# A change to a kernel

A Trainium2 kernel in raw Bass. Each change is traced through the code before it is run; then its result is given, and at the end why.

## The inputs

From the reference program:

~~~python
kernel_name = 'mk_macaron_d2_jaxref_r8_a08d59'
~~~

The reference program's inputs, by name, type and shape:

~~~text
L0_attn_x: float32 [8, 256, 256]
L0_attn_W_in: float32 [1024, 256]
L0_attn_conv_w: float32 [512, 4]
L0_attn_conv_b: float32 [512]
L0_attn_Wx: float32 [160, 512]
L0_attn_dt_ln_w: float32 [128]
L0_attn_b_ln_w: float32 [16]
L0_attn_c_ln_w: float32 [16]
L0_attn_Wdt: float32 [512, 128]
L0_attn_dt_bias: float32 [512]
L0_attn_A: float32 [512, 16]
L0_attn_D: float32 [512]
L0_attn_Wout: float32 [256, 512]
L0_ffn_gate_w: float32 [16, 256]
L0_ffn_w13: float32 [16, 352, 256]
L0_ffn_w2: float32 [16, 256, 176]
L0_ffn_sw13: float32 [704, 256]
L0_ffn_sw2: float32 [256, 352]
L1_attn_Wq: float32 [256, 256]
L1_attn_bq: float32 [256]
L1_attn_Wk: float32 [256, 256]
L1_attn_bk: float32 [256]
L1_attn_Wv: float32 [256, 256]
L1_attn_bv: float32 [256]
L1_attn_Wo: float32 [256, 256]
L1_attn_bo: float32 [256]
L1_ffn_SU_ug: float32 [256]
L1_ffn_SU_dp: float32 [1024]
L1_ffn_Wscale_ug: float32 [2048]
L1_ffn_Wscale_dp: float32 [256]
L1_ffn_W_up: float32 [1024, 256]
L1_ffn_W_gate: float32 [1024, 256]
L1_ffn_W_down: float32 [256, 1024]
~~~

## The kernel

This version passes the check below. Parts that the changes do not touch are left out, as marked.

~~~python
from contextlib import ExitStack
import numpy as np
import concourse.bass as bass
from concourse import mybir
F32 = mybir.dt.float32
F32R = mybir.dt.float32r
ALU = mybir.AluOpType
ACT = mybir.ActivationFunctionType
AX_X = mybir.AxisListType.X
P = 128
BATCH, SEQ, HID = 8, 256, 256
TOK = BATCH * SEQ
TILES = TOK // P
CHUNK = 512
NCH = TOK // CHUNK
KB = HID // P
EPS = 1e-5
NEXP, TOPK, EINT = 16, 6, 176
FEAT = NEXP * EINT + 2 * EINT
MOE_TILES = -(-FEAT // P)
MOE_G = 5
ONES_ROW = NEXP
INTER = 1024
FFN_TILES = INTER // P
# ... lines 25 to 27 left out
HEADS, HD = 16, 16
HSLOT = 32
HGRP = P // HSLOT
NGRP = HEADS // HGRP
MASKED = -1e30
class Sem:
    def __init__(self, k, name, per=0, credit=0, passes=0, total=0):
        self.per, key = per, k.kind + name
        if key in k.used:
            self.sem, self.base = k.used[key]
        else:
            self.sem, self.base = k.ctx.enter_context(k.nc.semaphore(key)), credit
            if credit:
                k.credits.append(self)
        k.used[key] = self.sem, self.base + (total or passes * per)
    def wait(self, eng, count, it=0):
        v = it * self.per + (count + self.base)
        if isinstance(v, int) and v <= 0:
            return
        eng.wait_ge(self.sem, v)
    def __rmatmul__(self, ins):
        ins.then_inc(self.sem, 1)
        return ins
class Kern:
    def __init__(self, nc, ctx):
        self.nc, self.ctx, self.kind, self.credits, self.used = nc, ctx, "", [], {}
        self.base = 20480
        self.psum = ctx.enter_context(nc.psum_tensor("psum", [P, 8, 512], F32))
        self.X = self.keep("X", [P, TILES, HID])
        self.xH = self.keep("xnT_hi", [P, KB, TOK], F32R)
        self.xL = self.keep("xnT_lo", [P, KB, TOK], F32R)
        self.acc_at = self.base
        self.accT = self.keep("accT", [P, KB, TOK])
        self.gate = self.keep("gate_table", [64, TOK], F32R)
        self.ident = self.keep("ident", [P, P])
        self.xst = self.keep("x_stage", [P, 2, 2, HID])
        self.st6 = self.keep("bn6", [P, 2, 2, 6])
        self.mv = self.keep("mean_var", [P, 2, 2, 2])
        self.rs = self.keep("rstd", [P, 2, 2])
        self.half = self.keep("minus_half", [P, 16])
        self.gw = self.keep("gate_w_raw", [P, KB, NEXP])
        self.gwp = self.keep("gate_w_parts", [P, KB, 2 * NEXP], F32R)
        self.lgT = self.keep("logitsT_parts", [2 * NEXP, CHUNK])
        self.fold = self.keep("add_parts", [2 * NEXP, NEXP])
        self.lg = self.keep("logits", [P, TILES, NEXP])
        self.ex = self.keep("exps", [P, TILES, NEXP])
        self.mx = self.keep("top8", [P, TILES, 8])
        self.rest = self.keep("not_chosen", [P, TILES, NEXP])
        self.red = self.keep("row_stats", [P, TILES])
        self.red2 = self.keep("row_stats2", [P, TILES])
        self.s_const = Sem(self, "const")
        self.s_init = Sem(self, "init")
        self.s_half = Sem(self, "half")
        self.s_own = Sem(self, "own")
        self.arena = self.base
    def own(self, e):
        e.sem_inc(self.s_own.sem, 1)
    def at(self, name, shape, dt, off):
        return self.nc.alloc_sbuf_tensor_at(name, list(shape), dt, offset=off)
# ... lines 87 to 90 left out
class Arena:
    def __init__(self, k, tag):
        self.k, self.tag, self.off = k, tag, k.arena
    def new(self, name, shape, dt=F32, over=None):
        off = self.off if over is None else over
        t = self.k.at(self.tag + name, shape, dt, off)
        end = off + -(-4 * int(np.prod(shape[1:])) // 32) * 32
        if over is None:
            self.off = end
        return t
def three(e, out, wH, wL, xH, xL, start, stop):
    e.matmul(out, wH, xH, start=start, stop=False)
    e.matmul(out, wH, xL, start=False, stop=False)
    return e.matmul(out, wL, xH, start=False, stop=stop)
class Tail:
    def __init__(self, k, tag, entry=False, last=False, route=False):
        self.k, self.entry, self.last, self.route = k, entry, last, route
        k.kind = "tail_"
        self.src_ready = None
        self.src = None
        if not entry:
            self.s_back = Sem(k, "back", 2, passes=NCH)
            self.s_add = Sem(k, "add", 2, credit=1, passes=NCH)
        if last:
            self.s_store = Sem(k, "store")
            return
        self.s_st = Sem(k, "bnst", 4, passes=NCH)
        self.s_ag = Sem(k, "bnag", 4, passes=NCH)
        self.s_ve = Sem(k, "vareps", 2, passes=NCH)
        self.s_rs = Sem(k, "rstd", 2, passes=NCH)
        self.s_xs = Sem(k, "xs", 2, passes=NCH)
        self.s_fw = Sem(k, "fw", 2, passes=NCH)
        self.s_xH = Sem(k, "xH", 2, credit=1, passes=NCH)
        self.s_xL = Sem(k, "xL", 2, credit=1, passes=NCH)
        if entry:
            self.s_in = [Sem(k, f"in{c}") for c in range(NCH)]
        if route:
            self.n = NCH if entry else 1
            self.r_lgT = Sem(k, "r_lgT", 1, passes=NCH)
            self.r_lgTs = Sem(k, "r_lgTs", 1, passes=NCH)
            self.r_lg = Sem(k, "r_lg", 1, passes=NCH)
            self.r_v = Sem(k, "r_v", 8 + 8 * self.n, passes=NCH // self.n)
            self.r_ex = Sem(k, "r_ex", 1, passes=NCH // self.n)
# ... lines 134 to 139 stand in the diff
        self.s_xH.wait(e, 2, c)
        self.s_xL.wait(e, 2, c)
        if self.route:
            self.r_cH.wait(e, 1, c)
            self.r_cL.wait(e, 1, c)
    def idle(self, e, c):
# ... lines 146 to 149 left out
        if self.route:
            self.r_cH.wait(e, 0, c)
            self.r_cL.wait(e, 0, c)
    def pe(self, e, c, slot):
        k, p = self.k, slot // 2
        if slot in (0, 2) and not self.entry:
            if slot == 0:
# ... lines 157 to 167 left out
        if slot in (1, 3) and not self.last:
# ... lines 169 to 184 left out
        if slot in (1, 3) and not self.last:
# ... lines 186 to 228 left out
    def choose(self, e, c, bank):
# ... lines 230 to 232 left out
        def step(ins, wait=True):
# ... lines 234 to 237 left out
        over = red.unsqueeze(2).broadcast_to([P, t, NEXP])
# ... lines 239 to 266 left out
    def sync(self, e):
        for c in range(NCH):
            self.s_add.wait(e, 2, c)
            e.dma_start(self.out[c * CHUNK:(c + 1) * CHUNK, :].rearrange("(n p) f -> p n f", p=P),
                        self.k.X[:, 4 * c:4 * c + 4, :]).then_inc(self.s_store.sem, 16)
        e.wait_ge(self.s_store.sem, 16 * NCH)
    def pool(self, e, c, slot):
        if slot in (0, 2) and not self.last:
# ... lines 275 to 280 left out
    def add(self, e, c, p):
        rows = self.k.X[:, bass.ds(c * 4 + 2 * p, 2), :]
# ... lines 283 to 310 left out
    def low(self, e, c, p):
# ... lines 312 to 316 left out
        e.tensor_tensor(k.xL[:, :, cols], self.bank(p).rearrange("p (k t) -> p k t", k=KB),
                        k.xH[:, :, cols].bitcast(F32), ALU.subtract) @ self.s_xL
    def dve(self, e, c, slot):
        p = slot // 2
        if slot in (0, 2):
# ... lines 322 to 324 left out
        if slot in (1, 3):
            self.low(e, c, p)
        if slot == 5:
            self.choose(e, c, self.bank())
        if slot == 6:
# ... lines 330 to 337 stand in the diff
        S = NCH * G
        self.S = S
        self.s_raw = [Sem(k, f"raw{i}", 32 if rows is not None else 16, passes=groups) for i in range(G)]
        self.s_wH = Sem(k, "wH", G, passes=groups)
        self.s_wL = Sem(k, "wL", G, passes=groups)
        self.s_gu = Sem(k, "gu", S, passes=groups)
        self.s_cb = Sem(k, "cb", S, passes=groups)
        self.s_dn = Sem(k, "dn", S, credit=G, passes=groups)
        self.s_silu = Sem(k, "silu", S, passes=groups)
        self.s_hH = Sem(k, "hH", S, passes=groups)
        self.s_t = Sem(k, "t", S, credit=2, passes=groups)
        self.s_h = Sem(k, "h", S, passes=groups) if rows is not None else None
        self.s_hL = Sem(k, "hL", S, credit=2, passes=groups)
        self.s_acc = Sem(k, "acc", 4, credit=1, passes=groups)
        self.s_zero = Sem(k, "zero", total=1)
# ... lines 353 to 367 stand in the diff
        if not last:
            with e.Fori(0, self.NG - 1) as g:
                for s in range(1, self.S):
                    step(g, s, False)
                step(g + 1, 0, False)
        for s in range(1, self.S):
            step(self.NG - 1, s, True)
    def tails(self, fn, e, s, late=0):
# ... lines 376 to 396 stand in the diff
                for t in range(self.G):
                    self.s_wH.wait(e, t + 1, g)
                    self.s_wL.wait(e, t + 1, g)
                    nxt = g * self.G + (self.G + t)
                    e.dma_start(self.raw[:, t, :], self.pack[bass.ds(nxt, 1), :, :].rearrange("o p n -> (o p) n")).then_inc(self.s_raw[t].sem, 16)
                    if self.rows is not None:
                        e.dma_start(self.raws[:, t, :], self.rows[bass.ds(nxt, 1), :, :].rearrange("o p n -> (o p) n")).then_inc(self.s_raw[t].sem, 16)
        if self.tail.last:
            self.tail.sync(e)
# ... lines 406 to 412 stand in the diff
            for slot in (0, 2):
                self.tail.pool(e, c, slot)
# ... lines 415 to 420 stand in the diff
        self.s_t.wait(e, s - 1, g)
        cols = slice(c * CHUNK, (c + 1) * CHUNK)
        for half in range(2):
            for kb in range(KB):
                w = slice((half * KB + kb) * P, (half * KB + kb + 1) * P)
                m = three(e, k.psum[:, b + half, :], self.wH[:, t, w], self.wL[:, t, w],
                          k.xH[:, kb, cols], k.xL[:, kb, cols], kb == 0, kb == KB - 1)
        m @ self.s_gu
    def cb(self, e, g, s):
        if self.rows is None:
            return
        c, t = divmod(s, self.G)
        e.matmul(self.k.psum[:, 4, :], self.rw[:, t, :], self.k.gate[:, c * CHUNK:(c + 1) * CHUNK],
                 start=True, stop=True) @ self.s_cb
    def down(self, e, g, s):
        c, t = divmod(s, self.G)
# ... lines 437 to 440 left out
        for ob in range(KB):
            w = slice(2 * KB * P + ob * P, 2 * KB * P + (ob + 1) * P)
            m = three(e, self.k.psum[:, 5 + ob, :], self.wH[:, t, w], self.wL[:, t, w],
# ... lines 444 to 454 stand in the diff
            elif not last:
                self.gu(e, g + 1, 0)
            self.down(e, g, s)
            if s + 1 < self.S:
                self.cb(e, g, s + 1)
            elif not last:
                self.cb(e, g + 1, 0)
            if last:
# ... lines 463 to 468 stand in the diff
        e.activation(self.wH[:, t, :], self.raw[:, t, :], ACT.Copy) @ self.s_wH
    def split_lo(self, e, g, t):
        if self.rows is not None:
            self.s_raw[t].wait(e, self.s_raw[t].per, g)
            self.s_dn.wait(e, t + 1 - self.G, g)
            e.tensor_copy(self.rw[:, t, :], self.raws[:, t, :])
        self.s_wH.wait(e, t + 1, g)
        e.tensor_tensor(self.wL[:, t, :], self.raw[:, t, :], self.wH[:, t, :].bitcast(F32),
                        ALU.subtract) @ self.s_wL
    def splits(self, fn, e, g, s, last):
        if s < self.G - 1:
            fn(e, g, s + 1)
        elif s == self.S - 1 and not last:
# ... lines 482 to 488 stand in the diff
            self.s_gu.wait(e, s + 1, g)
            self.s_hL.wait(e, s - 1, g)
            e.activation(self.hb[:, b, :], self.k.psum[:, 2 * b, :], ACT.Silu) @ self.s_silu
            (self.s_h or self.s_t).wait(e, s + 1, g)
            self.s_dn.wait(e, s - 1, g)
            e.activation(self.hH[:, b, :], self.hb[:, b, :], ACT.Copy) @ self.s_hH
# ... lines 495 to 505 stand in the diff
            cols = slice(c * CHUNK, (c + 1) * CHUNK)
            e.scalar_tensor_tensor(k.accT[:, :, cols], k.psum[:, 5:5 + KB, :], 0.5,
                                   k.accT[:, :, cols], ALU.mult, ALU.add) @ self.s_acc
        def step(g, s, last):
            b, (c, t) = s % 2, divmod(s, self.G)
            tail = self.tail if last and c and t < 5 else None
            self.splits(self.split_lo, e, g, s, last)
# ... lines 513 to 529 left out
            self.s_dn.wait(e, s - 1, g)
            e.tensor_tensor(self.hL[:, b, :], self.hb[:, b, :], self.hH[:, b, :].bitcast(F32),
                            ALU.subtract) @ self.s_hL
            if tail and t in (1, 3):
                tail.stats(e, c - 1, t // 2)
            if tail and t in (2, 4):
                tail.low(e, c - 1, t // 2 - 1)
# ... lines 537 to 543 stand in the diff
    def wait(self, eng, count, c):
        self.sem.wait(eng, self.shift + c + count)
class Entry:
# ... lines 547 to 549 left out
    def __init__(self, k, x, tail, prep):
        self.k, self.x, self.tail, self.prep = k, x, tail, prep
    def sync(self, e):
        for c in range(NCH):
            e.dma_start(self.k.X[:, 4 * c:4 * c + 4, :],
                        self.x[c * CHUNK:(c + 1) * CHUNK, :].rearrange("(n p) f -> p n f", p=P)
                        ).then_inc(self.tail.s_in[c].sem, 16)
    def tensor(self, e):
        t, ps = self.tail, self.k.psum
        def route(c):
# ... lines 560 to 602 left out
class Scan:
    def __init__(self, k, tag, ins, before, tail):
        self.k, self.ins, self.before, self.tail = k, ins, before, tail
# ... lines 606 to 648 left out
        self.s_o = Sem(k, "o", 1)
        self.s_fin = Sem(k, "fin", 1)
        self.s_v = Sem(k, "v", 14)
        self.s_load = Sem(k, "load")
        self.s_wh, self.s_wl = Sem(k, "wh"), Sem(k, "wl")
        self.s_one = Sem(k, "one")
        tail.src_ready, tail.src = self.s_fin, lambda c: self.fin
        a = Arena(k, tag)
        new = a.new
        self.wcols = [KB * 2 * IN, IB * XP, IN, IB * HID]
        total = sum(self.wcols)
        self.wH, self.wL = new("w_hi", [P, total], F32R), new("w_lo", [P, total], F32R)
        self.u = new("u", [P, IB, CHUNK])
        self.sg = new("silu_gate", [P, IB, CHUNK])
        at = a.off
# ... lines 664 to 666 left out
        at = a.off
        self.dA = new("decay", [P, 2, IB, CHUNK])
        small = Arena(k, tag)
        small.off = at
# ... lines 671 to 675 left out
        assert small.off <= a.off
        at = a.off
        self.st = [new(f"state{i}", [P, IB, CHUNK]) for i in range(self.NBUF)]
        self.raw = new("w_raw", [P, total], over=at)
        self.Bs = new("B_all", [P, 2, CHUNK])
        self.bc = new("BC", [64, CHUNK], F32R)
        self.fin = new("out", [P, KB, CHUNK], over=at + 3 * 4 * IB * CHUNK)
        self.cw, self.cb = new("conv_w", [P, IB, KCONV]), new("conv_b", [P, IB])
        self.lnw = [new("dt_ln", [P, 1]), new("bc_ln", [2 * NST, 1])]
        self.mean = [new("mean_ts", [P, P]), new("mean_bc", [2 * NST, 2 * NST])]
        self.eps = new("eps", [P, 1])
        self.dtb, self.A, self.D = new("dt_bias", [P, IB]), new("A", [P, IB, NST]), new("D", [P, IB])
# ... lines 688 to 693 stand in the diff
    NBUF = 4
    NORM = (RANK, 2 * NST)
    def weight(self, n, cols):
# ... lines 697 to 703 stand in the diff
        pre(0, lambda a, b: None)
        with e.Fori(0, NCH - 1) as c:
# ... lines 706 to 714 stand in the diff
            e.dma_start(self.raw[:, at:at + n], i[w]).then_inc(self.s_load.sem, 16)
            at += n
        for dst, name in ((self.cw, "conv_w"), (self.cb, "conv_b"), (self.lnw[0], "dt_ln"),
# ... lines 718 to 723 stand in the diff
        k = self.k
        self.before.ready(e, NCH - 1)
        e.memset(self.mean[0][:], 1.0 / RANK) @ self.s_one
        e.memset(self.eps[:], EPS) @ self.s_one
        def pre(c, tail):
# ... lines 729 to 736 left out
            e.memset(self.dA[:].rearrange("p a b (s t) -> p (a b s) t", t=SEQ)[:, :, 0], 0.0) @ self.s_dz
# ... lines 738 to 743 left out
        def main(c, more):
# ... lines 745 to 750 left out
                                self.Bs[:, n % 2, :].unsqueeze(1).broadcast_to([P, IB, CHUNK]),
                                ALU.mult) @ self.s_m1
# ... lines 753 to 761 stand in the diff
                w = self.weight(0, slice(kb * 2 * IN + m * P, kb * 2 * IN + (m + 1) * P))
                x = three(e, ps[:, bank, :], *w, k.xH[:, kb, cols], k.xL[:, kb, cols], kb == 0, kb == KB - 1)
            x @ self.s_in
        def x_proj(c, ib, rows=(0, 1)):
            self.s_ul.wait(e, ib + 1, c)
            for i in rows:
                a, n = ((0, RANK), (RANK, 2 * NST))[i]
                w = self.weight(1, slice(ib * XP + a, ib * XP + a + n))
# ... lines 770 to 777 left out
        def pre(c, tail):
# ... lines 779 to 814 left out
        def main(c, more):
# ... lines 816 to 836 left out
            for ib in range(IB):
                self.s_yl.wait(e, ib + 1, c)
                for ob in range(KB):
                    w = self.weight(3, slice(ib * HID + ob * P, ib * HID + (ob + 1) * P))
                    x = three(e, ps[:, 4 + ob, :], *w, self.uH[:, ib, :], self.uL[:, ib, :],
                              ib == 0, ib == IB - 1)
                if ib == IB - 1:
# ... lines 844 to 857 stand in the diff
            e.activation(self.u[:, m, :], self.u[:, m, :], ACT.Silu) @ self.s_u
            self.s_u.wait(e, m + 1, c)
            e.activation(self.uH[:, m, :], self.u[:, m, :], ACT.Copy) @ self.s_uh
# ... lines 861 to 863 left out
        def conv_in(c, m):
# ... lines 865 to 867 left out
            e.activation(self.hpad[:, m, :, KCONV - 1:], ps[:, m, :].rearrange("p (s t) -> p s t", s=2),
                         ACT.Copy) @ self.s_hp
            e.activation(self.u[:, m, :], ps[:, m, :], ACT.Identity, bias=self.cb[:, m:m + 1],
                         scale=self.cw[:, m, KCONV - 1:KCONV]) @ self.s_cv
        def pre(c, tail):
# ... lines 873 to 919 left out
        def main(c, more):
# ... lines 921 to 934 left out
            for m in range(IB):
                self.s_yg.wait(e, m + 1, c)
                e.activation(self.uH[:, m, :], self.u[:, m, :], ACT.Copy) @ self.s_yh
                if more and m:
                    conv_in(c + 1, m - 1)
            self.s_o.wait(e, 1, c)
            e.activation(self.fin[:], ps[:, 4:6, :], ACT.Copy) @ self.s_fin
            if more:
# ... lines 943 to 957 stand in the diff
                            ALU.subtract) @ sem
        def conv(c, m):
# ... lines 960 to 962 left out
            for tap in range(KCONV - 1):
                last = tap == KCONV - 2
                e.scalar_tensor_tensor(um, self.hpad[:, m, :, tap:tap + SEQ], self.cw[:, m, tap:tap + 1],
# ... lines 966 to 968 left out
        def pre(c, tail):
# ... lines 970 to 1011 left out
        def main(c, more):
# ... lines 1013 to 1017 left out
            for n in range(NST):
                st, cb = self.st[n % self.NBUF], ps[:, 5 + 2 * (n % 2), :]
# ... lines 1020 to 1026 left out
                if n < NST - 1:
                    e.tensor_tensor(st[:], st[:], cb.unsqueeze(1).broadcast_to([P, IB, CHUNK]),
                                    ALU.mult) @ self.s_z
                else:
                    for m in range(IB):
                        e.tensor_tensor(st[:, m, :], st[:, m, :], cb, ALU.mult) @ self.s_zb
            for m in range(IB):
# ... lines 1034 to 1036 left out
                self.s_v.wait(e, 10 + m + 1, c)
                e.tensor_tensor(self.u[:, m, :], self.u[:, m, :], self.sg[:, m, :], ALU.mult) @ self.s_yg
# ... lines 1039 to 1045 stand in the diff
        self.k, self.ins, self.before, self.tail = k, ins, before, tail
        k.kind = tag
        U = self.UNITS
        self.s_in = Sem(k, "in", 8)
        self.s_q = Sem(k, "q", 4)
        self.s_k = Sem(k, "k", 4)
        self.s_vT = Sem(k, "vT", 2)
        self.s_vTs = Sem(k, "vTs", 2)
        self.s_vt = Sem(k, "vt", 1)
        self.s_v = Sem(k, "v", 2)
        self.s_S = Sem(k, "S", U)
        self.s_max = Sem(k, "max", U)
        self.s_nm = Sem(k, "nm", U)
        self.s_exp = Sem(k, "exp", U)
        self.s_T = Sem(k, "T", U)
        self.s_pt = Sem(k, "pt", U)
        self.s_pv = Sem(k, "pv", U)
        self.s_rec = Sem(k, "rec", U)
        self.s_pn = Sem(k, "pn", U)
        self.s_oH = Sem(k, "oH", 4)
        self.s_oL = Sem(k, "oL", 4)
        self.s_o = Sem(k, "o", 1)
        self.s_fin = Sem(k, "fin", 1)
# ... lines 1069 to 1096 stand in the diff
            at += n
# ... lines 1098 to 1103 stand in the diff
        self.before.ready(e, NCH - 1)
        e.memset(self.v[:], 0.0) @ self.s_vz
        self.run(e, lambda c, tail: tail(0, 4), lambda c, more: None, self.tail.pool)
    @staticmethod
    def unit(u):
        b, i = divmod(u, 8)
        r, gg = i % HGRP, i // HGRP
# ... lines 1111 to 1117 stand in the diff
            s = 2 * (u % 2)
            if u >= 2:
                self.s_exp.wait(e, u - 1, c)
            for j in range(2):
                n = (j + 1) * P
                for x, (h, g) in enumerate(heads):
                    e.matmul(ps[:, s + j, x * n:(x + 1) * n],
                             self.q[r:r + HSLOT, g, b * SEQ + j * P:b * SEQ + (j + 1) * P],
                             self.kk[r:r + HSLOT, g, b * SEQ:b * SEQ + n], start=True, stop=False)
                    m = e.matmul(ps[:, s + j, (x + 1) * n - P:(x + 1) * n], self.one[:], self.mask[:],
# ... lines 1128 to 1151 left out
        def project(c, which, block, bank, sem):
# ... lines 1153 to 1157 left out
            x @ sem
# ... lines 1159 to 1165 left out
        def pre(c, tail):
# ... lines 1167 to 1184 left out
        def main(c, more):
# ... lines 1186 to 1201 left out
            for ob in range(KB):
                for g in range(NGRP):
                    w = self.weight(3, slice(g * HID + ob * P, g * HID + (ob + 1) * P))
                    x = three(e, ps[:, 4 + ob, :], *w, self.oH[:, g, :], self.oL[:, g, :],
                              g == 0, g == NGRP - 1)
# ... lines 1207 to 1220 stand in the diff
            s = 2 * (u % 2)
            self.s_nm.wait(e, u + 1, c)
            if u >= 3:
                self.s_T.wait(e, u - 2, c)
            for x in range(2):
                e.activation(self.p0[:, u % 3, x, :], ps[:, s, x * P:(x + 1) * P], ACT.Exp,
                             bias=self.nm[:, u % 3, x:x + 1], accum_out=self.sums[:, u % 3, x:x + 1])
                m = e.activation(self.p1[:, u % 3, x, :], ps[:, s + 1, x * SEQ:(x + 1) * SEQ], ACT.Exp,
# ... lines 1229 to 1231 left out
        def out_hi(c, n):
            b, gg = divmod(n, 2)
            self.s_pv.wait(e, 4 * n + 4, c)
            e.activation(self.oH[:, 2 * gg:2 * gg + 2, b * SEQ:(b + 1) * SEQ],
                         ps[:, 6 + gg, :].rearrange("p (x t) -> p x t", x=2), ACT.Copy) @ self.s_oH
# ... lines 1237 to 1241 left out
        def pre(c, tail):
            tail(0, 2)
            for ob in range(KB):
                self.s_vT.wait(e, ob + 1, c)
                e.activation(self.vT[:, ob, :], ps[:, 3 + ob, :], ACT.Identity, bias=self.bv[:, ob:ob + 1]) @ self.s_vTs
# ... lines 1247 to 1249 left out
            for j in range(2):
                e.activation(self.v[:, 2 * j:2 * j + 2, :, 0:HD],
                             ps[:, 5 + j, :].rearrange("p (a h d) -> p a h d", a=2, d=HD), ACT.Copy) @ self.s_v
        def main(c, more):
# ... lines 1254 to 1260 left out
            self.s_o.wait(e, 1, c)
            for ob in range(KB):
                m = e.activation(self.fin[:, ob, :], ps[:, 4 + ob, :], ACT.Identity, bias=self.bo[:, ob:ob + 1])
            m @ self.s_fin
# ... lines 1265 to 1280 stand in the diff
            if u >= 3:
                self.s_exp.wait(e, u - 2, c)
# ... lines 1283 to 1287 left out
        def divide(c, u):
# ... lines 1289 to 1291 left out
            for x in range(2):
                for p, at in ((self.p0, x), (self.p1, 2 + x)):
                    m = e.tensor_scalar(p[:, u % 3, x, :], p[:, u % 3, x, :],
                                        self.rec[:, u % 3, at:at + 1], None, ALU.mult)
# ... lines 1296 to 1303 left out
        def out_lo(c, n):
            b, gg = divmod(n, 2)
            self.s_oH.wait(e, n + 1, c)
            at = (slice(None), slice(2 * gg, 2 * gg + 2), slice(b * SEQ, (b + 1) * SEQ))
            e.tensor_tensor(self.oL[at], ps[:, 6 + gg, :].rearrange("p (x t) -> p x t", x=2),
                            self.oH[at].bitcast(F32), ALU.subtract) @ self.s_oL
        def pre(c, tail):
            tail(0, 1)
            for g in range(NGRP):
                self.s_in.wait(e, NGRP + g + 1, c)
                bank = (6, 0, 1, 2)[g]
                e.scalar_tensor_tensor(self.kk[:, g, :].rearrange("p (s t) -> p s t", s=2),
                                       ps[:, bank, :].rearrange("p (s t) -> p s t", s=2),
                                       self.bk[:, g:g + 1],
                                       self.pat[:, g, :].unsqueeze(1).broadcast_to([P, 2, SEQ]),
# ... lines 1319 to 1322 left out
        def main(c, more):
# ... lines 1324 to 1326 left out
            for u in range(self.UNITS):
# ... lines 1328 to 1330 left out
                    divide(c, u + 1)
                take(c, u)
# ... lines 1333 to 1339 stand in the diff
    DOWN = INTER ** -0.5
    def __init__(self, k, ins, pack, behind):
        self.k, self.ins, self.pack = k, ins, pack
        k.kind = "prep_"
        self.s_load = Sem(k, "load")
        self.s_su = Sem(k, "su")
        self.s_mm = Sem(k, "mm")
        self.s_ev = Sem(k, "ev")
        self.s_bf = Sem(k, "bf")
        self.s_k = Sem(k, "k")
        self.s_out = Sem(k, "out")
        self.s_d = Sem(k, "d")
        arena = Arena(k, "prep_")
        arena.off = behind
        new = arena.new
        self.ug, self.dn = new("ug", [P, KB, 2 * INTER]), new("dn", [P, FFN_TILES, HID])
        self.had = new("had", [P, P])
        self.su, self.sd = new("su", [P, KB]), new("sd", [P, FFN_TILES])
        self.cu, self.cd = new("cu", [P, 2 * INTER]), new("cd", [P, HID])
        self.t1 = new("t1", [P, 2, 512])
        self.sum = new("sum", [P, KB, 512])
        self.k2 = new("k2", [P, self.NB, KB, 512])
        self.d = [new("d", [P, FFN_TILES, HID]), self.dn]
        assert arena.off <= k.nc.sbuf_usable_end, arena.off
    def load(self, e):
        i = self.ins
        for dst, src in ((self.had[:], i["had"]), (self.ug[:], i["ffn_ug"]), (self.dn[:], i["ffn_dn"]),
                         (self.su[:], i["su_ug"]), (self.sd[:], i["su_dp"]),
                         (self.cu[:], i["c_ug"].partition_broadcast(P)),
                         (self.cd[:], i["c_dp"].partition_broadcast(P))):
            e.dma_start(dst, src).then_inc(self.s_load.sem, 16)
    def store(self, e):
        for n in range(self.NB):
            self.s_k.wait(e, 2 * n + 2)
            for kb in range(KB):
                at = ((n // 2) * KB + kb) * P
                e.dma_start(self.pack[4 * (n % 2):4 * (n % 2) + 4, :, at:at + P].rearrange("t p f -> p t f"),
                            self.k2[:, n, kb, :].rearrange("p (t f) -> p t f", f=P)).then_inc(self.s_out.sem, 16)
        self.s_d.wait(e, 7 + FFN_TILES)
        e.dma_start(self.pack[:, :, 2 * KB * P:].rearrange("t p f -> p t f"), self.d[1][:]).then_inc(self.s_out.sem, 16)
        e.wait_ge(self.s_out.sem, 16 * (KB * self.NB + 1))
    def tensor(self, e, n):
        if n == 0:
            e.wait_ge(self.s_load.sem, 16 * 7)
# ... lines 1384 to 1405 left out
    def vector(self, e, n):
        if n == 0:
            e.wait_ge(self.s_load.sem, 16 * 7)
# ... lines 1409 to 1420 left out
    def pool(self, e):
        self.s_ev.wait(e, self.NB + 1)
        for stage, h in enumerate((1, 2, 4)):
# ... lines 1424 to 1427 left out
            e.tensor_tensor(b[:, :, 1, :], a[:, :, 0, :], a[:, :, 1, :], ALU.subtract) @ self.s_d
        self.s_d.wait(e, 6)
        for t in range(FFN_TILES):
            e.tensor_scalar(self.d[1][:, t, :], self.d[1][:, t, :], self.sd[:, t:t + 1], None,
                            ALU.mult) @ self.s_d
        self.s_d.wait(e, 6 + FFN_TILES)
        e.tensor_tensor(self.d[1][:], self.d[1][:], self.cd[:].unsqueeze(1).broadcast_to([P, FFN_TILES, HID]),
                        ALU.mult) @ self.s_d
def program(nc, ins, out, stages=6):
    with ExitStack() as ctx:
        k = Kern(nc, ctx)
        x = ins["x"].rearrange("b s f -> (b s) f")
        tails = [Tail(k, "t0_", entry=True, route=True)]
        pack = nc.dram_tensor("ffn_pack", [FFN_TILES, P, SwiGLU.WCOLS], F32, kind="Internal").ap()
        parts = []
        for n in range(1, stages + 1):
            tails.append(Tail(k, f"t{n}_", last=(n == stages), route=(n == 2 and n < stages)))
# ... lines 1445 to 1451 stand in the diff
                    entry = Entry(k, x, tails[0], prep)
            if n == 2:
                parts.append(Scan(k, "scan_", ins, tails[n - 1], tails[n]))
            if n in (4, 6):
# ... lines 1456 to 1461 stand in the diff
            for s in k.credits:
                e.sem_inc(s.sem, s.base)
            e.dma_start(k.ident[:], ins["ident"]).then_inc(k.s_const.sem, 16)
            e.dma_start(k.gw[:], ins["gate_w"]).then_inc(k.s_const.sem, 16)
            e.dma_start(k.fold[:], ins["add_parts"]).then_inc(k.s_const.sem, 16)
            entry.sync(e)
# ... lines 1468 to 1473 stand in the diff
        def _(e):
            e.memset(k.half[:], -0.5) @ k.s_half
            k.s_half.wait(e, 1)
            moe.zero(e)
            for p in [entry, prep] + parts:
                p.pool(e)
        @block.vector
        def _(e):
            e.memset(k.gate[0:32, :].bitcast(F32), 1.0) @ k.s_init
            e.memset(k.gate[32:64, :].bitcast(F32), 0.0) @ k.s_init
            e.wait_ge(k.s_const.sem, 48)
            e.tensor_copy(k.gwp[:, :, 0:NEXP], k.gw[:]) @ k.s_init
            k.s_init.wait(e, 3)
            e.tensor_tensor(k.gwp[:, :, NEXP:], k.gw[:], k.gwp[:, :, 0:NEXP].bitcast(F32),
                            ALU.subtract) @ k.s_init
            for p in [entry] + parts:
# ... lines 1490 to 1496 left out
        def _(e):
            e.wait_ge(k.s_const.sem, 48)
# ... lines 1499 to 1503 left out
def layout(inputs):
# ... lines 1505 to 1511 left out
    parts = []
# ... lines 1513 to 1522 left out
    rows = np.zeros((full, 64), f32)
    f = np.arange(FEAT)
    expert = np.minimum(f // EINT, ONES_ROW)
    rows[f, expert] = 1.0
# ... lines 1527 to 1541 left out
    slot = (np.arange(HEADS)[:, None] * HSLOT + np.arange(HD)).ravel()
# ... lines 1543 to 1559 left out
    slopes = np.array([first * first ** i for i in range(HEADS)], dtype=f32)
    pat = np.zeros((HEADS * HSLOT, SEQ), f32)
    pat[pos] = -slopes[:, None] * (SEQ - 1 - np.arange(SEQ, dtype=f32))[None, :]
# ... lines 1563 to 1575 left out
def kernel(**inputs):
# ... lines 1577 to 1580 left out
    ins = {n: nc.dram_tensor(n, list(v.shape), mybir.dt.from_np(v.dtype), kind="ExternalInput").ap()
# ... lines 1582 to 1585 left out
~~~

## The check

Each version is built for the chip and then run in the instruction-level simulator with its race detector on. The run must end, and the outputs must be finite and agree with the reference within bounds. A version can fail by a data race, a semaphore race, a deadlock, NaN or inf, wrong values, a read of memory that it has not written, or a refusal by the build. The simulator fills memory that was never written with NaN and refuses most reads of bytes that still belong to an earlier tile. The race detector takes semaphore waits and drains, with what follows from them, as order. Queue order serves between TensorE's matmuls and transposes, except in the row-tile case below; on another engine it does not order a compute instruction's write after an earlier compute instruction's read, whatever the distance. It also counts as data races, when nothing orders them, two engines on one PSUM bank and 32-partition quadrant, reads included; two matmuls from different row tiles of one tiling mode into one bank and quadrant; and two Pool instructions in which different Q7 cores both read or both write the same 16 partitions, the cores being counted from each operand's start partition. A wait on an engine's compute instruction covers its earlier compute instructions. Most reads of SBUF or PSUM bytes last written under another tensor's name are refused, padding included.

## Change 1, to the kernel above

~~~diff
--- before.py
+++ after.py
@@ -134,6 +134,11 @@
             self.r_cT = Sem(k, "r_cT", 1, passes=NCH)
             self.r_cH = Sem(k, "r_cH", 1, credit=1, passes=NCH)
             self.r_cL = Sem(k, "r_cL", 1, credit=1, passes=NCH)
+    def final(self, fn, e, lead=None):
+        for slot in range(7 if self.route else 4):
+            fn(e, NCH - 1, slot)
+            if slot == 1 and lead:
+                lead(e)
     def bank(self, p=1):
         return self.k.psum[:, 6 + p if self.entry else 7, :]
     def ready(self, e, c):
@@ -330,8 +335,10 @@
             self.gates_lo(e, c, self.bank())
 class SwiGLU:
     WCOLS = 2 * KB * P + HID
-    def __init__(self, k, tag, groups, G, pack, rows, before, tail, early=False):
-        self.early = early
+    MOE_END = 4 * MOE_G * (3 * WCOLS + 2 * P) + 4 * 6 * CHUNK
+    FFN_END = 4 * FFN_TILES * 2 * WCOLS + 4 * 6 * CHUNK
+    def __init__(self, k, tag, groups, G, pack, rows, before, tail):
+        self.prev = self.next = None
         self.k, self.NG, self.G, self.pack, self.rows = k, groups, G, pack, rows
         self.before, self.tail = before, tail
         k.kind = "glu_"
@@ -353,15 +360,19 @@
         tail.src_ready, tail.src = _Shifted(self.s_acc, 4 * (groups - 1)), \
             lambda c: k.accT[:, :, c * CHUNK:(c + 1) * CHUNK]
         a = Arena(k, tag)
-        self.raw = a.new("w_raw", [P, G, self.WCOLS])
-        self.raws = a.new("rows_raw", [64, G, P])
+        if rows is not None:
+            self.raw = a.new("w_raw", [P, G, self.WCOLS])
+            self.raws = a.new("rows_raw", [64, G, P])
+            self.rw = a.new("rows", [64, G, P], F32R)
+        else:
+            self.raw = a.new("w_raw", [P, G, self.WCOLS], over=k.nc.sbuf_usable_end - 4 * G * self.WCOLS)
         self.wH = a.new("w_hi", [P, G, self.WCOLS], F32R)
         self.wL = a.new("w_lo", [P, G, self.WCOLS], F32R)
-        self.rw = a.new("rows", [64, G, P], F32R)
         self.end = a.off
         self.hb = a.new("hidden", [P, 2, CHUNK])
         self.hH = a.new("hidden_hi", [P, 2, CHUNK], F32R)
         self.hL = a.new("hidden_lo", [P, 2, CHUNK], F32R)
+        assert a.off - k.arena == (self.FFN_END if rows is None else self.MOE_END)
     def over_groups(self, e, step):
         last = self.NG == 1
         step(0, 0, last)
@@ -376,21 +387,23 @@
         c, t = divmod(s, self.G)
         if c and late <= t < 4 + late:
             fn(e, c - 1, t - late)
-    def after(self, fn, e):
-        for slot in range(4):
-            fn(e, NCH - 1, slot)
-        if self.tail.route:
-            for c in range(NCH):
-                for slot in (4, 5, 6):
-                    fn(e, c, slot)
+    def after(self, fn, e, lead=None):
+        self.tail.final(fn, e, lead)
+    def freed(self, e):
+        self.s_dn.wait(e, self.S, self.NG - 1)
+    def clear(self, e):
+        if self.rows is None:
+            self.prev.before.ready(e, NCH - 1)
+        else:
+            self.prev.freed(e)
     def first(self, e):
         for t in range(self.G):
             e.dma_start(self.raw[:, t, :], self.pack[t]).then_inc(self.s_raw[t].sem, 16)
             if self.rows is not None:
                 e.dma_start(self.raws[:, t, :], self.rows[t]).then_inc(self.s_raw[t].sem, 16)
     def sync(self, e):
-        if not self.early:
-            self.before.ready(e, NCH - 1)
+        if self.prev:
+            self.clear(e)
             self.first(e)
         if self.NG > 1:
             with e.Fori(0, self.NG - 1) as g:
@@ -406,7 +419,7 @@
     def zero(self, e):
         e.memset(self.k.accT[:], 0.0) @ self.s_zero
     def pool(self, e):
-        if not self.early:
+        if self.prev:
             self.before.ready(e, NCH - 1)
             self.zero(e)
         for c in range(NCH):
@@ -415,6 +428,8 @@
     def gu(self, e, g, s):
         c, t = divmod(s, self.G)
         k, b = self.k, 2 * (s % 2)
+        if t == 0:
+            self.before.ready(e, c)
         if c == 0:
             self.s_wH.wait(e, t + 1, g)
             self.s_wL.wait(e, t + 1, g)
@@ -444,11 +459,8 @@
                       self.hH[:, s % 2, :], self.hL[:, s % 2, :], t == 0, t == self.G - 1)
         m @ self.s_dn
     def tensor(self, e):
-        for c in range(NCH):
-            self.before.ready(e, c)
-            if c == 0:
-                self.gu(e, 0, 0)
-                self.cb(e, 0, 0)
+        self.gu(e, 0, 0)
+        self.cb(e, 0, 0)
         def step(g, s, last):
             if s + 1 < self.S:
                 self.gu(e, g, s + 1)
@@ -463,6 +475,12 @@
                 self.tails(self.tail.pe, e, s)
         self.over_groups(e, step)
         self.after(self.tail.pe, e)
+    def lead_act(self, e):
+        self.prev.freed(e)
+        self.split_hi(e, 0, 0)
+    def lead_dve(self, e):
+        self.prev.freed(e)
+        self.split_lo(e, 0, 0)
     def split_hi(self, e, g, t):
         self.s_raw[t].wait(e, self.s_raw[t].per, g)
         self.s_dn.wait(e, t + 1 - self.G, g)
@@ -482,7 +500,8 @@
             fn(e, g + 1, 0)
     def scalar(self, e):
         self.before.ready(e, NCH - 1)
-        self.split_hi(e, 0, 0)
+        if not self.prev:
+            self.split_hi(e, 0, 0)
         def step(g, s, last):
             b = s % 2
             self.splits(self.split_hi, e, g, s, last)
@@ -495,11 +514,12 @@
             if last:
                 self.tails(self.tail.act, e, s, late=1)
         self.over_groups(e, step)
-        self.after(self.tail.act, e)
+        self.after(self.tail.act, e, self.next and self.next.lead_act)
     def vector(self, e):
         k = self.k
         self.before.ready(e, NCH - 1)
-        self.split_lo(e, 0, 0)
+        if not self.prev:
+            self.split_lo(e, 0, 0)
         self.s_zero.wait(e, 1)
         def take(g, c):
             self.s_dn.wait(e, (c + 1) * self.G, g)
@@ -537,7 +557,7 @@
             if s == self.S - 1 and last:
                 take(g, NCH - 1)
         self.over_groups(e, step)
-        self.after(self.tail.dve, e)
+        self.after(self.tail.dve, e, self.next and self.next.lead_dve)
 class _Shifted:
     def __init__(self, sem, shift):
         self.sem, self.shift = sem, shift
@@ -688,6 +708,7 @@
         self.eye = new("state_pick_raw", [64, 2 * NST])
         self.pick = new("state_pick", [64, 2 * NST], F32R)
         assert a.off <= k.nc.sbuf_usable_end, a.off
+        assert at >= SwiGLU.MOE_END + k.arena
         acc = Arena(k, tag)
         acc.off = k.acc_at
         self.uH, self.uL = acc.new("u_hi", [P, IB, CHUNK], F32R), acc.new("u_lo", [P, IB, CHUNK], F32R)
@@ -697,7 +718,7 @@
         at = sum(self.wcols[:n])
         s = slice(at + cols.start, at + cols.stop)
         return self.wH[:, s], self.wL[:, s]
-    def run(self, e, pre, main, fn):
+    def run(self, e, pre, main, fn, lead=None):
         slots = 7 if self.tail.route else 4
         def tail_of(c):
             return lambda a, b: [fn(e, c, slot) for slot in range(a, min(b, slots))]
@@ -706,9 +727,30 @@
             main(c, True)
             pre(c + 1, tail_of(c))
         main(NCH - 1, False)
-        tail_of(NCH - 1)(0, 7)
-    def sync(self, e):
-        self.before.ready(e, NCH - 1)
+        self.tail.final(fn, e, lead)
+    def freed(self, e):
+        self.s_o.wait(e, 1, NCH - 1)
+    def lead_act(self, e):
+        self.prev.freed(e)
+        e.wait_ge(self.s_load.sem, 16 * self.LOADS)
+        n = self.wcols[0]
+        e.activation(self.wH[:, 0:n], self.raw[:, 0:n], ACT.Copy) @ self.s_wh
+    def lead_dve(self, e):
+        self.s_wh.wait(e, 1)
+        n = self.wcols[0]
+        e.tensor_tensor(self.wL[:, 0:n], self.raw[:, 0:n], self.wH[:, 0:n].bitcast(F32),
+                        ALU.subtract) @ self.s_wl
+    def rest_act(self, e):
+        n = self.wcols[0]
+        e.activation(self.wH[:, n:], self.raw[:, n:], ACT.Copy) @ self.s_wh
+    def rest_dve(self, e):
+        n = self.wcols[0]
+        self.s_wh.wait(e, 2)
+        e.tensor_tensor(self.wL[:, n:], self.raw[:, n:], self.wH[:, n:].bitcast(F32),
+                        ALU.subtract) @ self.s_wl
+        self.s_wl.wait(e, 2)
+    LOADS = 13
+    def load(self, e):
         i = self.ins
         at = 0
         for w, n in zip(("W_in", "Wx", "Wdt", "Wout"), self.wcols):
@@ -718,6 +760,7 @@
                           (self.lnw[1], "bc_ln"), (self.dtb, "dt_bias"), (self.A, "A"), (self.D, "D"),
                           (self.eye, "state_pick"), (self.mean[1], "mean_bc")):
             e.dma_start(dst[:], i[name]).then_inc(self.s_load.sem, 16)
+    def sync(self, e):
         if self.tail.last:
             self.tail.sync(e)
     def pool(self, e):
@@ -753,9 +796,7 @@
         self.run(e, pre, main, self.tail.pool)
     def tensor(self, e):
         k, ps = self.k, self.k.psum
-        self.before.ready(e, NCH - 1)
         self.s_wl.wait(e, 1)
-        self.s_one.wait(e, 2)
         def project(c, m, bank):
             cols = bass.ds(c * CHUNK, CHUNK)
             for kb in range(KB):
@@ -844,14 +885,16 @@
                     x @ self.s_o
                 if more:
                     project(c + 1, ib, ib)
+        self.before.ready(e, NCH - 1)
         for m in range(IB):
             project(0, m, m)
+        self.s_wl.wait(e, 2)
+        self.s_one.wait(e, 2)
         self.run(e, pre, main, self.tail.pe)
     def scalar(self, e):
         k, ps = self.k, self.k.psum
         self.before.ready(e, NCH - 1)
-        e.wait_ge(self.s_load.sem, 16 * 13)
-        e.activation(self.wH[:], self.raw[:], ACT.Copy) @ self.s_wh
+        self.rest_act(e)
         self.s_one.wait(e, 2)
         def high(c, m):
             self.s_conv.wait(e, m + 1, c)
@@ -943,15 +986,13 @@
                 conv_in(c + 1, IB - 1)
         for m in range(IB):
             conv_in(0, m)
-        self.run(e, pre, main, self.tail.act)
+        self.run(e, pre, main, self.tail.act, self.next and self.next.lead_act)
     def vector(self, e):
         k, ps = self.k, self.k.psum
         self.before.ready(e, NCH - 1)
-        e.wait_ge(self.s_load.sem, 16 * 13)
+        e.wait_ge(self.s_load.sem, 16 * self.LOADS)
         e.tensor_copy(self.pick[:], self.eye[:])
-        self.s_wh.wait(e, 1)
-        e.tensor_tensor(self.wL[:], self.raw[:], self.wH[:].bitcast(F32), ALU.subtract) @ self.s_wl
-        self.s_wl.wait(e, 1)
+        self.rest_dve(e)
         def low(c, m, high, sem):
             high.wait(e, m + 1, c)
             e.tensor_tensor(self.uL[:, m, :], self.u[:, m, :], self.uH[:, m, :].bitcast(F32),
@@ -1039,7 +1080,7 @@
                 if m:
                     low(c, m - 1, self.s_yh, self.s_yl)
             low(c, IB - 1, self.s_yh, self.s_yl)
-        self.run(e, pre, main, self.tail.dve)
+        self.run(e, pre, main, self.tail.dve, self.next and self.next.lead_dve)
 class Attention:
     UNITS = 16
     def __init__(self, k, tag, ins, before, tail):
@@ -1069,28 +1110,35 @@
         self.s_vz = Sem(k, "vz")
         self.s_load, self.s_wh, self.s_wl = Sem(k, "load"), Sem(k, "wh"), Sem(k, "wl")
         tail.src_ready, tail.src = self.s_fin, lambda c: self.fin
-        new = Arena(k, tag).new
+        a = Arena(k, tag)
+        new = a.new
         self.wcols = [KB * NGRP * P, KB * NGRP * P, KB * HID, NGRP * HID]
         total = sum(self.wcols)
-        self.raw = new("w_raw", [P, total])
         self.wH, self.wL = new("w_hi", [P, total], F32R), new("w_lo", [P, total], F32R)
         self.q, self.kk = new("q", [P, NGRP, CHUNK]), new("k", [P, NGRP, CHUNK])
         self.vT, self.v = new("vT", [P, KB, CHUNK]), new("v", [P, 4, HEADS, HSLOT])
+        self.one = new("ident_r", [P, P], F32R)
+        self.mask = new("mask", [P, P], F32R)
+        self.bqs = new("bq_scaled", [P, NGRP])
+        a.off = max(a.off, SwiGLU.FFN_END + k.arena)
+        at = a.off
+        self.raw = new("w_raw", [P, total])
+        end, a.off = a.off, at
         self.p0, self.p1 = new("p0", [P, 3, 2, P]), new("p1", [P, 3, 2, SEQ])
         self.pt = new("pT", [P, 2, 2, 3 * P])
+        a.off = max(a.off, end)
+        self.pat, self.mraw = new("slopes", [P, NGRP, SEQ]), new("mask_raw", [P, P])
+        self.bq, self.bk = new("bq", [P, NGRP]), new("bk", [P, NGRP])
+        self.bv, self.bo = new("bv", [P, KB]), new("bo", [P, KB])
         self.mx, self.nm = new("max", [P, 3, 4]), new("neg_max", [P, 3, 4])
         self.sums, self.rec = new("sums", [P, 3, 4]), new("recip", [P, 3, 4])
         self.oH, self.oL = new("o_hi", [P, NGRP, CHUNK], F32R), new("o_lo", [P, NGRP, CHUNK], F32R)
         self.fin = new("out", [P, KB, CHUNK])
-        self.pat = new("slopes", [P, NGRP, SEQ])
-        self.mraw, self.mask = new("mask_raw", [P, P]), new("mask", [P, P], F32R)
-        self.one = new("ident_r", [P, P], F32R)
-        self.bq, self.bk = new("bq", [P, NGRP]), new("bk", [P, NGRP])
-        self.bv, self.bo = new("bv", [P, KB]), new("bo", [P, KB])
-        self.bqs = new("bq_scaled", [P, NGRP])
-    weight, run = Scan.weight, Scan.run
-    def sync(self, e):
-        self.before.ready(e, NCH - 1)
+        assert a.off <= k.nc.sbuf_usable_end - 4 * FFN_TILES * SwiGLU.WCOLS, a.off
+    LOADS = 10
+    weight, run, freed = Scan.weight, Scan.run, Scan.freed
+    lead_act, lead_dve, rest_act, rest_dve = Scan.lead_act, Scan.lead_dve, Scan.rest_act, Scan.rest_dve
+    def load(self, e):
         i, at = self.ins, 0
         for w, n in zip(("Wq", "Wk", "Wv", "Wo"), self.wcols):
             e.dma_start(self.raw[:, at:at + n], i[w]).then_inc(self.s_load.sem, 16)
@@ -1098,6 +1146,8 @@
         for dst, name in ((self.pat, "slopes"), (self.mraw, "mask"), (self.bq, "bq"), (self.bk, "bk"),
                           (self.bv, "bv"), (self.bo, "bo")):
             e.dma_start(dst[:], i[name]).then_inc(self.s_load.sem, 16)
+    def sync(self, e):
+        self.load(e)
         if self.tail.last:
             self.tail.sync(e)
     def pool(self, e):
@@ -1111,7 +1161,6 @@
         return b, HSLOT * r, [(g * HGRP + r, g) for g in (2 * gg, 2 * gg + 1)]
     def tensor(self, e):
         k, ps = self.k, self.k.psum
-        self.before.ready(e, NCH - 1)
         self.s_wl.wait(e, 1)
         def scores(c, u):
             b, r, heads = self.unit(u)
@@ -1207,14 +1256,15 @@
             x @ self.s_o
             if more:
                 queries(c + 1, (2, 3))
+        self.before.ready(e, NCH - 1)
         queries(0, range(NGRP))
+        self.s_wl.wait(e, 2)
         self.run(e, pre, main, self.tail.pe)
     def scalar(self, e):
         k, ps = self.k, self.k.psum
         self.before.ready(e, NCH - 1)
-        e.wait_ge(self.s_load.sem, 16 * 10)
-        e.activation(self.wH[:], self.raw[:], ACT.Copy) @ self.s_wh
-        self.s_wl.wait(e, 1)
+        self.rest_act(e)
+        self.s_wl.wait(e, 2)
         self.s_vz.wait(e, 1)
         def exps(c, u):
             b, r, heads = self.unit(u)
@@ -1265,16 +1315,15 @@
             if more:
                 queries(c + 1, (2, 3))
         queries(0, range(NGRP))
-        self.run(e, pre, main, self.tail.act)
+        self.run(e, pre, main, self.tail.act, self.next and self.next.lead_act)
     def vector(self, e):
         k, ps = self.k, self.k.psum
         self.before.ready(e, NCH - 1)
-        e.wait_ge(self.s_load.sem, 16 * 10)
+        e.wait_ge(self.s_load.sem, 16 * self.LOADS)
         e.tensor_copy(self.mask[:], self.mraw[:])
         e.tensor_copy(self.one[:], k.ident[:])
         e.tensor_scalar(self.bqs[:], self.bq[:], HD ** -0.5, None, ALU.mult)
-        self.s_wh.wait(e, 1)
-        e.tensor_tensor(self.wL[:], self.raw[:], self.wH[:].bitcast(F32), ALU.subtract) @ self.s_wl
+        self.rest_dve(e)
         def maxima(c, u):
             s, m = 2 * (u % 2), self.mx[:, u % 3, :]
             self.s_S.wait(e, u + 1, c)
@@ -1333,7 +1382,7 @@
                 if u >= 5 and u % 4 == 1:
                     out_lo(c, u // 4 - 1)
             out_lo(c, 3)
-        self.run(e, pre, main, self.tail.dve)
+        self.run(e, pre, main, self.tail.dve, self.next and self.next.lead_dve)
 class Prep:
     NB = 2 * INTER // 512
     UP = HID ** -0.5
@@ -1445,7 +1494,7 @@
             tails[n].out = out.rearrange("b s f -> (b s) f")
             if n in (1, 3):
                 parts.append(SwiGLU(k, f"moe{n}_", MOE_TILES // MOE_G, MOE_G, ins["moe_pack"],
-                                    ins["gate_rows"], tails[n - 1], tails[n], early=(n == 1)))
+                                    ins["gate_rows"], tails[n - 1], tails[n]))
                 if n == 1:
                     moe = parts[0]
                     prep = Prep(k, ins, pack, moe.end)
@@ -1456,6 +1505,9 @@
                 parts.append(SwiGLU(k, f"ffn{n}_", 1, FFN_TILES, pack, None, tails[n - 1], tails[n]))
             if n == 5:
                 parts.append(Attention(k, "attn_", ins, tails[n - 1], tails[n]))
+            if n > 1:
+                parts[-1].prev, parts[-2].next = parts[-2], parts[-1]
+                parts[-1].next = None
         block = ctx.enter_context(nc.Block())
         @block.sync
         def _(e):
@@ -1468,6 +1520,8 @@
             prep.load(e)
             moe.first(e)
             prep.store(e)
+            for p in parts[1:2]:
+                p.load(e)
             for p in parts:
                 p.sync(e)
         @block.gpsimd
~~~

### Trace

**Step 1. The hunks in order.**
- `Tail.final`: last-chunk slots, with a `lead` callback after slot 1.
- `SwiGLU.__init__`: `MOE_END`, `FFN_END` and `prev`/`next`. The ffn `raw` moves to the top of SBUF, and `rw` moves ahead of `wH`.
- `after`, `freed`, `clear`, `sync`, `pool`: new conditions for weight loads and for zeroing `accT`.
- `gu`/`tensor`: `before.ready(e, c)` at t == 0 instead of four waits up front.
- `lead_act`/`lead_dve`, `scalar`, `vector`: the first split runs in the previous part's tail.
- `Scan`: an assert on `at`. Weights split in two steps (`s_wh`, `s_wl` reach 2). `load` leaves `sync`, and its wait is removed.
- `Attention`: new layout, with `raw` at `max(a.off, FFN_END + k.arena)`. `load` is called from `sync` with no wait.
- `program`: prev/next links, and `p.load(e)` for `parts[1:2]`.

**Step 2. Sizes.** KB = 2, HID = 256 and WCOLS = 768. MoE has G = 5, so `raw` 15360, `raws` 2560, `rw` 2560, `wH` 15360 and `wL` 15360 end at 51200. The hidden buffers add 3 × 4096, giving 63488. `MOE_END` = 4·5·(2304+256) + 12288 = 63488, which agrees. Ffn: 2 × 24576 + 12288 = 61440 = `FFN_END`. Both asserts hold. MOE_TILES = ceil(3168/128) = 25, so NG = 5.

**Step 3. Can PE in moe1 touch banks 5 and 6 while the entry tail still uses bank 6?** `gu(0,0)` now waits only for chunk 0 explicitly. At c == 0 it also waits for `s_wH`/`s_wL`, which come from ACT and DVE after `self.before.ready(e, NCH - 1)`, since `prev` is None. Those increments order PE behind all of entry. For c = 1..3, `if t == 0: self.before.ready(e, c)` covers both the `xH`/`xL` reads and the gates that `cb` reads next.

**Step 4. Scan's early load.** It follows `prep.store`, which ends with `e.wait_ge(self.s_out.sem, ...)`. Every stored product comes after the prep reads that feed it. The assert `at >= SwiGLU.MOE_END + k.arena` keeps `raw` and the tensors behind it above moe1's 63488 bytes. There are 4 weights and 9 small tensors, 13 loads in all, equal to `LOADS`. No overlap shows here.

**Step 5. Scan's lead.** ACT waits `self.prev.freed(e)`, moe1's last `s_dn`, and then `s_load`. DVE waits `s_wh` at 1, so it inherits that order. PE waits `s_wl` at 1 and uses only the `W_in` columns. Before `run` it waits `s_wl` at 2, which also covers `pick`, written earlier on DVE. Each semaphore has a single incrementing engine, so value 1 can only mean the lead.

**Step 6. moe3's lead and load.** `clear` waits `Scan.freed`, that is `s_o` for chunk 3. Its `raw` and `raws` (0 to 17920) lie over Scan's weights, which PE has finished with. `wL[:, 0]` at 35840 lies over `u`. Its last readers feed `s_yl`, which PE waited for before `s_o`. `fin` sits above `MOE_END`, so the tail still reads it intact. PE's `cb(0,0)` overwrites bank 4 after ACT's `fin` copy, which the tail's source semaphore stands for. The exact wait lines of `pe` are left out.

**Step 7. ffn4's load.** The sync queue runs moe3's `Fori` for g = 0..3 and then `ffn4.sync`. There `clear` takes `self.prev.before.ready(e, NCH - 1)`, the readiness of tail t2. DVE passed that before its moe3 steps, so the wait is met at once and says nothing about moe3's end. The destination at the top of SBUF clears moe3's 63488 bytes: the resident tensors end near 105 KB, far enough below.

Semaphores: `k.kind = "glu_"`, so `raw{i}` is one semaphore for moe3 and ffn4. moe3's group 4 load of slot 0 adds 32, and its wait is for base + 160. ffn4's `first` adds 16 to the same semaphore with no wait for group 4's loads. With `raw` landed (16) and ffn4's 16, the wait could pass while `raws` is still missing. The Trainium skill's DMA page warns of exactly this for two DMAs in flight on one semaphore, and completion does not follow issue order. Formerly the sync wait for t3 lay between them. This is a real semaphore race.

**Step 8. Attention's load.** Next on the queue is `attn.sync`. ffn4 has NG = 1 and is not last, so its `sync` adds no further wait. `Attention.sync` begins with `self.load(e)`, also without a wait. The removed line is `self.before.ready(e, NCH - 1)`. Are its destinations free while moe3 still runs?

Layout: wcols 1024 + 1024 + 512 + 1024 = 3584, so `wH` and `wL` end at 28672. `q` and `k` reach 45056, `vT` 49152, `v` 57344, `one` and `mask` 58368, and `bqs` 58400. `max(58400, 61440)` places `raw` at 61440..75776.

moe3's hidden buffers: `hb` 51200..55296, `hH` 55296..59392, `hL` 59392..63488. Slot 1 of `hL` is 61440..63488, the first 2048 bytes of attention's `raw`. The DMA of `Wq` (4096 bytes per partition) writes straight over `hL[:, 1, :]`.

**Step 9. When does it land?** Sync's last loop trip needs `s_wH`/`s_wL` of t = 4 in group 3, split at s = 3. The ffn4 and attention DMAs follow around s = 4 of group 3. DVE writes `hL[:, 1, :]` at s = 5, 7, ..., and PE's `down` reads it, through group 4. Nothing orders the `Wq` write against those accesses. The previous slot-1 read, `down` at s = 3, is not ordered before it either. If DVE writes last, ACT's later read of `raw` also finds bytes under `hidden_lo`'s name.

**Step 10. The rest.** ffn4's own buffers end at 61440, so attention's `raw` avoids them. Its slopes and biases sit above `raw`. ffn6 waits for t4 before loading its `raw`, and attention's assert keeps it below that area. `LOADS = 10` matches 4 + 6.

**Step 11. Weighing.** Two faults stand: the shared `s_raw` increments and the overwrite of `hL` slot 1. moe3's wait that ffn4's increment could wrongly meet for slot 0 comes only at s = 19 of group 3. The unordered `Wq` write meets an `hL` access around s = 3 to 5, and no timing separates them by a semaphore. The forecast is a data race, with a semaphore-race report as the main alternative.

Verdict before the run: it fails with a data race (chance of passing: 4 in 100).

### Result

The version was refused by the build.

~~~text
AssertionError: SBUF tensor ffn4_w_raw_135 offset=204792 not aligned to 32
  line 1505, in program: parts.append(SwiGLU(k, f"ffn{n}_", 1, FFN_TILES, pack, None, tails[n - 1], tails[n]))
  line 368, in __init__: self.raw = a.new("w_raw", [P, G, self.WCOLS], over=k.nc.sbuf_usable_end - 4 * G * self.WCOLS)
  line 96, in new: t = self.k.at(self.tag + name, shape, dt, off)
  line 86, in at: return self.nc.alloc_sbuf_tensor_at(name, list(shape), dt, offset=off)
~~~

## Trying a fix

The message's 204792 is the `over` argument of ffn4's `w_raw`: `sbuf_usable_end` minus 4·8·768 = 24576, so the usable end is 229368. It leaves remainder 24 modulo 32, and so does 204792; the changed `over=` line never rounds. Rounding down gives 204768. Rounding up would pass the end. The same top placement squeezes attention: counted from 20480, resident tensors end likely at 105248 (`keep` is left out), and attention needs 102272 more, ending at 207520, above its assert's 204792. Its `fin` fits in `accT`, idle between tail 4 and ffn6's zeroing. Steps 7 and 8 named two further faults. Waiting for the last group's `s_wH` and `s_wL` in `SwiGLU.sync` orders ffn4's loads behind moe3's `s_raw` waits, and attention's loads behind tail 3.

~~~diff
--- before.py
+++ after.py
@@ -366,5 +366,6 @@
             self.rw = a.new("rows", [64, G, P], F32R)
         else:
-            self.raw = a.new("w_raw", [P, G, self.WCOLS], over=k.nc.sbuf_usable_end - 4 * G * self.WCOLS)
+            self.raw = a.new("w_raw", [P, G, self.WCOLS],
+                             over=(k.nc.sbuf_usable_end - 4 * G * self.WCOLS) // 32 * 32)
         self.wH = a.new("w_hi", [P, G, self.WCOLS], F32R)
         self.wL = a.new("w_lo", [P, G, self.WCOLS], F32R)
@@ -415,4 +416,6 @@
                     if self.rows is not None:
                         e.dma_start(self.raws[:, t, :], self.rows[bass.ds(nxt, 1), :, :].rearrange("o p n -> (o p) n")).then_inc(self.s_raw[t].sem, 16)
+        self.s_wH.wait(e, self.G, self.NG - 1)
+        self.s_wL.wait(e, self.G, self.NG - 1)
         if self.tail.last:
             self.tail.sync(e)
@@ -1134,5 +1137,5 @@
         self.sums, self.rec = new("sums", [P, 3, 4]), new("recip", [P, 3, 4])
         self.oH, self.oL = new("o_hi", [P, NGRP, CHUNK], F32R), new("o_lo", [P, NGRP, CHUNK], F32R)
-        self.fin = new("out", [P, KB, CHUNK])
+        self.fin = new("out", [P, KB, CHUNK], over=k.acc_at)
         assert a.off <= k.nc.sbuf_usable_end - 4 * FFN_TILES * SwiGLU.WCOLS, a.off
     LOADS = 10
~~~

ffn's `raw` now starts at 204768, and attention likely ends at 203424, so its assert holds. The sync queue waits only for splits whose loads it has already issued, so no cycle arises. ffn4's last splits follow ACT's wait for tail 3, which frees `hL` before the `Wq` write. `accT` is read by tail 4 before attention writes `fin`, and ffn6 zeroes it after tail 5. The main risk is an ordering or name rule in the left-out lines. Chance of passing: 77 in 100.

The patched version passed the check.

The pass confirms that the patched version builds and clears the check; it was not run on a chip. It cures the refusal. No run tested the `fin` hunk or the added waits alone, and the 105248 rests on the left-out `keep`. The waits also order moe1 and ffn6, which need none. ffn4's loads give up overlap with moe3's last splits, and attention's with ffn4's. Separate `raw` semaphores plus a tail 3 wait in `Attention.sync` would do instead.

## Why change 1 failed

The rule that a tensor placed by hand must start on a multiple of 32 bytes comes from the message. `Arena.new` rounds only `end`, and passes an `over` offset through untouched. Before the change the ffn `raw` was the first tensor from `k.arena`, with no `over`, so its offset never depended on the end of SBUF.

On a chip. The build refuses this version, so no program exists and nothing reaches a chip.

The trace in hindsight. Step 2 summed the ffn sizes and passed over the `over=` offset. Step 7 asked only whether "the destination at the top of SBUF" cleared moe3. Neither tested its alignment, although `Arena.new` visibly rounds to 32. The remainder 24 is not printed before the run, so that exact message was at most a suspicion.

A refusal could still be derived, given that the left-out `keep` likely rounds to 32 as `Arena.new` does. Step 10 claimed "attention's assert keeps it below that area" without adding. Even a full 224 KiB of SBUF gives a limit of 204800, below attention's end, so that assert would fail (not run by itself). The patched version moves the 4096 bytes of `fin` to `acc_at`, leaving an end of 203424.

The faults of steps 7 to 9 stand as readings, not run: shared `raw{i}` increments, and `Wq` landing on `hL`. The patched version still shares `raw{i}`, but the waits for `s_wH` and `s_wL` after the load loop order ffn4's increments after moe3's waits on it, and the `Wq` write after the last use of `hL`. Step 11 ranked them first although a build refusal precedes any race.

To carry over. When a change places a buffer by subtracting from the end of SBUF, check that the offset is a multiple of 32, and add up every tensor that must fit below it instead of trusting the assert to hold. Settle both before looking for races.
